# A change to a kernel

A Trainium2 kernel in raw Bass. Each change is traced through the code before it is run; then its result is given, and at the end why.

## The inputs

The reference program's inputs, by name, type and shape:

~~~text
x: float32 [4, 256, 256]
ctx_512: float32 [4, 256, 64]
g_xattn: float32 [1]
g_ffn: float32 [1]
L0_xattn_W0: float32 [8, 64, 32]
L0_xattn_a_self0: float32 [8, 32]
L0_xattn_a_neigh0: float32 [8, 32]
L0_xattn_b0: float32 [8, 32]
L0_xattn_W1: float32 [8, 256, 32]
L0_xattn_a_self1: float32 [8, 32]
L0_xattn_a_neigh1: float32 [8, 32]
L0_xattn_b1: float32 [8, 32]
L0_ffn_w_router: float32 [8, 256]
L0_ffn_wg: float32 [8, 640, 256]
L0_ffn_wu: float32 [8, 640, 256]
L0_ffn_wd: float32 [8, 256, 640]
L0_ffn_sg: float32 [2, 640, 256]
L0_ffn_su: float32 [2, 640, 256]
L0_ffn_sd: float32 [2, 256, 640]
~~~

## The kernel

This version passes the check below. Parts that the changes do not touch are left out, as marked.

~~~python
import itertools
from contextlib import ExitStack
import concourse.bass as bass
from concourse import mybir
F32 = mybir.dt.float32
BF16 = mybir.dt.bfloat16
U32 = mybir.dt.uint32
I32 = mybir.dt.int32
ALU = mybir.AluOpType
ACT = mybir.ActivationFunctionType
AX = mybir.AxisListType
P = 128
B, N, D = 4, 256, 256
F_IN = 64
HEADS, FO = 8, 32
E, NSH, I = 8, 2, 640
T = B * N
HV = N // P
TT = T // P
KC = D // P
IC = I // P
TOPK = 2
SLOT_TILES = TOPK * TT + E - 1
REGION = T + P
REGIONS = E + 1
ROW = D + 8
W_COL, ID_COL = D, D + 1
QUAD = 4
UNITS = HV * HEADS // QUAD
LAYERS = 2
LEAK = 0.2
MASK = 1e10
EPS = 1e-5
BIG = 3.0e38
GU = 2 * I
W_GU, W_DOWN = KC * GU, IC * D
W_EXP = W_GU + W_DOWN
# ... lines 38 to 47 stand in the diff
RING = 3
WEIGHTS_AHEAD = 2
PEELED = 4
ROUTED_LOOPS = (SLOT_TILES - WEIGHTS_AHEAD - PEELED) // SLOTS_IN
N_PARAMS = 2 * LAYERS * D + 2
QUADS = HEADS // QUAD
ORDER = ((0, 0), (1, 0), (2, 0), (0, 1), (3, 0), (1, 1), (2, 1), (3, 1))
STREAM = len(ORDER)
ALL_UNITS = STREAM * UNITS
# ... lines 57 to 64 stand in the diff
    return UNITS * (ORDER.index((n, 1)) + 1) + steps
TURN_X_NORM = {step_after(n, UNITS): n for n in range(PAIR)}
COPY_X_NORM = {step_after(n, UNITS + 1): n for n in range(PAIR)}
CHOOSE = {step_after(n, UNITS + 2 + k): (n, k) for n in range(PAIR) for k in range(2)}
# ... lines 69 to 74 stand in the diff
    if w < FIRST_FILL:
        return ()
    if w < SECOND_FILL:
        first = 2 * (w - FIRST_FILL) - 1
        return tuple((0, s) if 0 <= s < PIECES + len(DOWNS) else None for s in (first, first + 1))
    first = 2 * (w - SECOND_FILL) - 1
# ... lines 81 to 91 stand in the diff
        def bank(name, shape, dt=F32):
            return stack.enter_context(nc.psum_tensor(name, shape, dt))[(slice(None),) * len(shape)]
        def sem(name):
            return stack.enter_context(nc.semaphore(name))
# ... lines 96 to 106 left out
        gate_tanh = sb("gate_tanh", [P, 3, N])
        gate_silu = sb("gate_silu", [P, 3, N])
        y_sb = sb("y_sb", [P, HV, D])
# ... lines 110 to 117 stand in the diff
            for s in shape[1:]:
                n *= s
            n = n if dt == F32 else (n + 1) // 2
            a = scratch_at[0]
            scratch_at[0] = a + n
            assert scratch_at[0] <= E * W_EXP
            v = weights[:, a:a + n]
            if dt != F32:
                v = v.bitcast(dt)
            if len(shape) == 3:
                v = v.rearrange("p (a b) -> p a b", a=shape[1])
            return v
        x_in = [carve([P, HV, D]) if n < PAIR else sb(f"x_in{n}", [P, HV, D]) for n in range(B)]
        spare_in = tile_in.rearrange("p s r -> p (s r)")
        spare_t = tile_t.rearrange("p s k n -> p (s k n)")
        mask = [carve([P, HV, D]) for n in range(PAIR)] + [
            spare_in[:, n * HV * D:(n + 1) * HV * D].rearrange("p (h d) -> p h d", h=HV) for n in range(B - PAIR)]
# ... lines 135 to 145 stand in the diff
        sums = carve([P, PAIR, HV * HEADS])
        o_inv = carve([P, HV * HEADS])
        invb = carve([P, QUADS, N])
# ... lines 149 to 156 left out
        wa_prod = [att_exp] + elu
        a_of = params_sb[:, 0:2 * LAYERS * D].rearrange("p (l s h f) -> p l s h f", l=LAYERS, s=SIDES, h=HEADS)
        gates = params_sb[:, 2 * LAYERS * D:2 * LAYERS * D + 2]
# ... lines 160 to 173 stand in the diff
        ld_ctx = [sem(f"ld_ctx{c}") for c in range(PAIR)]
        ld_shared = sem("ld_shared")
# ... lines 176 to 188 stand in the diff
        sums_inverted, invb_turned, invb_copied = sem("sums_inverted"), sem("invb_turned"), sem("invb_copied")
        h0_ready, h1_ready, h1_turned, h1_read = sem("h0_ready"), sem("h1_ready"), sem("h1_turned"), sem("h1_read")
        ld_bias, bias_ready = sem("ld_bias"), sem("bias_ready")
        x_norm_ready, x_norm_turned, x_norm_copied = sem("x_norm_ready"), sem("x_norm_turned"), sem("x_norm_copied")
        rows_copied, router_ready, router_exped = sem("rows_copied"), sem("router_ready"), sem("router_exped")
        both_ready, ranks_ready, ranks_read = sem("both_ready"), sem("ranks_ready"), sem("ranks_read")
        sent_ready, st_early_rows, st_late_rows = sem("sent_ready"), sem("st_early_rows"), sem("st_late_rows")
        gu_ready, tanh_ready, silu_ready, hid_ready = sem("gu_ready"), sem("tanh_ready"), sem("silu_ready"), sem("hid_ready")
        y_ready, y_saved, st_base = sem("y_ready"), sem("y_saved"), sem("st_base")
        fill_step, st_fill, table_ready = sem("fill_step"), sem("st_fill"), sem("table_ready")
        r_gu, r_tanh, r_silu, r_hid = sem("r_gu"), sem("r_tanh"), sem("r_silu"), sem("r_hid")
        r_y, r_ysb = sem("r_y"), sem("r_ysb")
        r_ld = [sem(f"r_ld{i}") for i in range(SLOTS_IN)]
# ... lines 202 to 209 left out
        before = sb("before", [P, HV * E])
        next_row = sb("next_row", [P, E])
        pos_f = sb("pos_f", [P, TOPK, HV])
        pos = sb("pos", [P, B, TOPK, HV], U32)
        token_id = sb("token_id", [P, HV])
# ... lines 215 to 219 left out
        expert_i = sb("expert_i", [P, SLOT_TILES], I32)
        row_i = sb("row_i", [P, SLOT_TILES], I32)
        ramp_pri = sb("ramp_pri", [P, E])
# ... lines 223 to 229 stand in the diff
        pad_row = sb("pad_row", [P, ROW])
        zero_row = sb("zero_row", [P, D])
        block = stack.enter_context(nc.Block())
        @block.sync
        def _(sp):
            def load_ctx(n):
                sp.dma_start(ctx_sb[n % PAIR][0:F_IN, :], ctx_t[n]).then_inc(ld_ctx[n % PAIR], 16)
            def load_x(n):
                sp.dma_start(x_in[n], x[n * N:(n + 1) * N, :].rearrange("(h p) d -> p h d", p=P)).then_inc(ld_x[n], 16)
            first = LAYERS * D
            sp.dma_start(params_sb[0:F_IN, 0:first],
                         params[0:first].rearrange("(o d) -> o d", o=1).to_broadcast([F_IN, first])).then_inc(ld_params0, 16)
# ... lines 242 to 245 left out
                [P, N_PARAMS - first])).then_inc(ld_params, 16)
            sp.dma_start(w1_sb, w1.rearrange("(k p) n -> p k n", p=P)).then_inc(ld_w1, 16)
            sp.dma_start(bias[:, 0, :], bias_t).then_inc(ld_bias, 16)
# ... lines 249 to 265 stand in the diff
            sp.wait_ge(x_norm_ready, HV * B)
            sp.wait_ge(y_saved, PAIR)
            sp.wait_ge(st_early_rows, 16 * TOPK * HV * PAIR)
# ... lines 269 to 274 stand in the diff
            FULL = SLOT_TILES // SLOTS_IN - 1
            with sp.Fori(1, 1 + FULL) as q:
                for s in range(SLOTS_IN):
                    j = SLOTS_IN * q + s
                    sp.wait_ge(r_add, 16 * (j - SLOTS_IN + 1))
                    load_tile(j, s)
            for j in range(SLOTS_IN * (1 + FULL), SLOT_TILES):
                sp.wait_ge(r_add, 16 * (j - SLOTS_IN + 1))
                load_tile(j, j % SLOTS_IN)
            sp.wait_ge(r_add, 16 * SLOT_TILES)
# ... lines 285 to 311 stand in the diff
            pool.memset(pad_row, 0.0).then_inc(fill_step, 1)
            pool.wait_ge(fill_step, 2)
            pool.iota(pad_row[:, ID_COL:ID_COL + 1].bitcast(I32), pattern=[[0, 1]], base=T,
                      channel_multiplier=1).then_inc(fill_step, 1)
            for n in range(B):
                for k in range(TOPK):
                    pool.memset(rows[n][k][:, :, ID_COL + 1:ROW], 0.0).then_inc(ramp_ready, 1)
# ... lines 319 to 334 left out
            def make_mask(n, c):
                pool.wait_ge(inv_ready, n + 1)
                for half in range(HV):
                    pool.tensor_scalar(mask[n][:, half, :], x_in[n][:, half, :], stats[c][:, half, 6:7], stats[c][:, half, 7:8],
                                       ALU.subtract, ALU.mult).then_inc(mask_step, 1)
                pool.wait_ge(mask_step, HV * (n + 1))
                pool.tensor_scalar(mask[n], mask[n], 1.0, MASK, ALU.subtract, ALU.mult).then_inc(mask_ready, 1)
            for n in range(B):
                power(n, n % PAIR)
                make_mask(n, n % PAIR)
                if n == 1:
                    pool.wait_ge(ld_w1, 16)
                    pool.wait_ge(ld_params, 16)
                    for k in range(KC):
                        pool.tensor_tensor(wa_prod[1 + k].rearrange("p a (h f) -> p a h f", f=FO),
                                           w1_sb[:, k, :].rearrange("p (s h f) -> p s h f", s=1, h=HEADS).to_broadcast([P, SIDES, HEADS, FO]),
# ... lines 351 to 357 stand in the diff
                power(B + n, n % PAIR)
# ... lines 359 to 364 stand in the diff
                pool.sem_inc(pool_passed, 1)
                pool.indirect_dma_start(
                    out=out, out_offset=bass.IndirectOffsetOnAxis(ap=tile_in[:, slot, ID_COL:ID_COL + 1].bitcast(U32), axis=0),
                    in_=y_sb[:, y_slot, :], in_offset=None, compute_op=ALU.add).then_inc(r_add, 16)
# ... lines 369 to 375 left out
        def _(pe):
            def feature_sources(L):
                n, layer = ORDER[L]
                if layer == 0:
# ... lines 380 to 402 stand in the diff
                if L > 0:
                    pe.wait_ge(feat_copied, L)
                if L >= PAIR:
                    pe.wait_ge(invb_copied, L - 1)
                src = feature_sources(L)
                for half in range(HV):
                    for k, (v, w, wa) in enumerate(src):
# ... lines 410 to 434 stand in the diff
                mm.then_inc(probs_turned, 1)
            def weigh(w):
                L, u = w // UNITS, w % UNITS
                half, quad = u // 2, u % 2
                if u == 0:
                    pe.wait_ge(feat_copied, L + 1)
# ... lines 441 to 443 left out
                for m in range(HV):
                    for i in range(QUAD):
                        h = quad * QUAD + i
                        mm = pe.matmul(ps_o[i * FO:(i + 1) * FO, quad * N + half * P:quad * N + (half + 1) * P],
# ... lines 448 to 452 left out
            def turn_rows(src, done):
                for half in range(HV):
                    for k in range(KC):
                        mm = pe.transpose(ps_t[:, (k * HV + half) * P:(k * HV + half + 1) * P],
                                          src[:, half, k * P:(k + 1) * P], ident)
                mm.then_inc(done, 1)
            def spread_inverse(L):
# ... lines 460 to 463 left out
                for quad in range(QUADS):
                    for half in range(HV):
                        a = half * HEADS + quad * QUAD
                        v = inv_wide[:, a:a + QUAD, :].rearrange("p h f -> p (h f)")
                        mm = pe.transpose(ps_f[:, quad * N + half * P:quad * N + (half + 1) * P], v, ident)
                mm.then_inc(invb_turned, 1)
            def turn_h1(L):
                n = ORDER[L][0]
                pe.wait_ge(h1_ready, n + 1)
                for half in range(HV):
                    for quad in range(QUADS):
                        mm = pe.transpose(ps_t[:, half * D + quad * P:half * D + (quad + 1) * P],
# ... lines 476 to 480 left out
            def router(n, dst):
                pe.wait_ge(x_norm_copied, n + 1)
                for half in range(HV):
                    for k in range(KC):
                        mm = pe.matmul(dst[:, half * E:(half + 1) * E], x_norm_t[n % PAIR][:, k, half * P:(half + 1) * P],
# ... lines 486 to 495 left out
            def gate_up(n, i, dst):
                base = SHARED_AT + i // IC * W_GU
                for part, col in enumerate(gate_col(i % IC)):
                    for k in range(KC):
                        a = base + k * GU + col
                        mm = pe.matmul(dst[:, part * N:(part + 1) * N], weights[:, a:a + P],
                                       x_norm_t[n % PAIR][:, k, :], start=(k == 0), stop=(k == KC - 1))
                mm.then_inc(gu_ready, 1)
            def down(n, half, e, dst):
                for i in range(IC):
                    a = SHARED_DOWN_AT + e * W_DOWN + i * D
                    mm = pe.matmul(dst, hid_shared[:, e, i, half * P:(half + 1) * P], weights[:, a:a + D],
                                   start=(e == 0 and i == 0), stop=(e == NSH - 1 and i == IC - 1))
                if half == HV - 1 and e == NSH - 1:
                    mm.then_inc(y_ready, 1)
            def shared_piece(n, i):
                m = PIECES * (n - 1) + i
                if i == 0:
# ... lines 514 to 521 stand in the diff
            def filler(slot):
                n, piece = slot
                if n > 0:
                    shared_piece(n, piece)
                    return
                if piece == 0:
# ... lines 528 to 559 stand in the diff
                        pe.wait_ge(router_exped, 2)
# ... lines 561 to 585 stand in the diff
            def shared_down(n, e, half):
                pe.wait_ge(hid_ready, PIECES * n + IC * (e + 1))
                if e == 0 and half == 0:
                    pe.wait_ge(probs_copied, ALL_UNITS)
# ... lines 590 to 595 left out
            pe.wait_ge(invb_copied, STREAM)
# ... lines 597 to 623 left out
            def turn_in(q, r):
# ... lines 625 to 628 left out
                for k in range(KC):
                    mm = pe.transpose(ps_t[:, k * P:(k + 1) * P], tile_in[:, r % SLOTS_IN, k * P:(k + 1) * P], ident)
                mm.then_inc(r_xt, 1)
            def gate_chunk(q, r, c):
# ... lines 633 to 639 left out
                for i in range(cw // P):
                    for part, col in enumerate(gate_col(c0 // P + i)):
                        for k in range(KC):
                            a = k * GU + col
                            mm = pe.matmul(ps_chunk[c][:, part * cw + i * P:part * cw + (i + 1) * P], ring[r % RING][:, a:a + P],
# ... lines 645 to 649 left out
            def down_tile(q, r):
# ... lines 651 to 655 left out
                for i in range(IC):
                    mm = pe.matmul(ps_o[:, 0:D], hid_t[:, r % 2, i * P:(i + 1) * P],
# ... lines 658 to 678 left out
            pe.wait_ge(y_saved, B)
# ... lines 680 to 684 left out
            for s in range(PEELED + SLOTS_IN * ROUTED_LOOPS, SLOT_TILES + 1):
                step(0, s)
        @block.scalar
# ... lines 688 to 698 stand in the diff
                act.wait_ge(feat_ready, L + 1)
# ... lines 700 to 708 stand in the diff
                for i in range(QUAD):
                    v = logits[:, w % AHEAD, i * N:(i + 1) * N]
                    s = u * QUAD + i
                    ins = act.activation(v, v, ACT.Exp, bias=neg_max[:, w % AHEAD, i:i + 1], scale=-1.0,
                                         accum_out=sums[:, L % PAIR, s:s + 1])
                ins.then_inc(probs_ready, 1)
            def copy_turned(w):
                act.wait_ge(probs_turned, w + 1)
                act.activation(probs_t[:, w % 2, :], ps_pt, ACT.Copy).then_inc(probs_copied, 1)
# ... lines 718 to 722 left out
            def elu_exponent(L):
                act.wait_ge(o_read, L + 1)
                for quad in range(QUADS):
                    ins = act.activation(att_exp[:, quad, :], att[:, quad, :], ACT.Exp, bias=bias_col(0, ORDER[L][1], quad))
                ins.then_inc(exp_ready, 1)
            def copy_x_norm(n):
                act.wait_ge(x_norm_turned, n + 1)
                act.activation(x_norm_t[n % PAIR].rearrange("p k n -> p (k n)"), ps_t, ACT.Copy).then_inc(x_norm_copied, 1)
            def router_exponent(n, src):
# ... lines 732 to 734 left out
                act.activation(router_exp, src[:, 0:HV * E].rearrange("p (a e) -> p a e", a=HV), ACT.Exp, scale=-1.0).then_inc(router_exped, 1)
            def tanh_piece(n, i, s):
                act.wait_ge(gu_ready, PIECES * n + i + 1)
                act.activation(gate_tanh[:, s, :], ps_chunk[s][:, 0:N], ACT.Tanh, scale=0.5).then_inc(tanh_ready, 1)
# ... lines 739 to 755 stand in the diff
                    copy_x_norm(COPY_X_NORM[w])
                if u == 2 and 2 <= L + 1 < STREAM:
                    copy_features(L + 1)
                if w + 1 < ALL_UNITS:
                    exponent(w + 1)
                if slots_now and slots_now[0] and slots_now[0][1] < PIECES:
                    tanh_piece(*slots_now[0], piece_bank(*slots_now[0]))
# ... lines 763 to 768 stand in the diff
                    tanh_piece(*slots_now[1], piece_bank(*slots_now[1]))
                if w == SECOND_FILL:
# ... lines 771 to 826 left out
        def _(dve):
            count = [0]
            def link(ins):
                count[0] += 1
                ins.then_inc(dstep, 1)
# ... lines 832 to 846 stand in the diff
                project(0, F_IN, True)
            def project_second(k):
                dve.wait_ge(prod_ready, k)
                project(k, P, k == KC)
            def row_stats(src, c, nth):
                for half in range(HV):
                    dve.bn_stats(stats[c][:, half, 0:6], src[:, half, :]).then_inc(bn_ready, 1)
                dve.wait_ge(bn_ready, HV * (nth + 1))
                for half in range(HV):
                    ins = dve.bn_aggr(stats[c][:, half, 6:8], stats[c][:, half, 0:6])
                link(ins)
                dve.tensor_scalar(stats[c][:, :, 7:8], stats[c][:, :, 7:8], EPS, None, ALU.add).then_inc(var_ready, 1)
            def mask_stats(n):
                dve.wait_ge(ld_x[n], 16)
# ... lines 861 to 881 stand in the diff
                    ins = dve.tensor_tensor_reduce(v, v, mask[n][:, u // 2, :], -1.0, BIG, ALU.add, ALU.min,
                                                   neg_max[:, w % AHEAD, i:i + 1])
                ins.then_inc(max_ready, 1)
            def invert_sums(L):
                dve.wait_ge(probs_ready, UNITS * (L + 1))
# ... lines 887 to 889 left out
            def divide(L):
# ... lines 891 to 893 left out
                dve.tensor_tensor(att, ps_o.rearrange("p (a n) -> p a n", a=QUADS), invb, ALU.mult).then_inc(o_read, 1)
                dve.wait_ge(o_read, L + 1)
                for quad in range(QUADS):
                    ins = dve.tensor_scalar(elu[c][:, quad, :], att[:, quad, :], bias_col(1, ORDER[L][1], quad),
                                            bias_col(2, ORDER[L][1], quad), ALU.max, ALU.add)
                link(ins)
            def end_elu(L):
                n, layer = ORDER[L]
# ... lines 902 to 927 left out
            def save_base(n, src):
                dve.wait_ge(y_ready, n + 1)
                if n > 0:
                    dve.wait_ge(st_base, 16 * n)
                dve.scalar_tensor_tensor(out=y_sb, in0=src, scalar=tanh_gates[:, 1:2], in1=x_in[n],
                                         op0=ALU.mult, op1=ALU.add).then_inc(y_saved, 1)
# ... lines 934 to 954 left out
            def place(n, src):
# ... lines 956 to 960 left out
                dve.tensor_tensor(next_row, next_row, src[:, HV * E:(HV + 1) * E], ALU.add).then_inc(ranks_read, 1)
                dve.wait_ge(ranks_read, n + 1)
                dve.wait_ge(rows_copied, n + 1)
                for k in range(TOPK):
# ... lines 965 to 968 left out
                    link(dve.tensor_tensor(sel[:, k, :], sel[:, k, :], before, ALU.mult))
                    link(dve.tensor_reduce(pos_f[:, k, :], te(sel[:, k, :]), AX.X, ALU.add))
# ... lines 971 to 976 stand in the diff
                                       ramp_128.rearrange("p (o t) -> p o t", o=1).to_broadcast([P, E, TT]), ALU.is_gt))
                link(dve.tensor_reduce(tiles_r[:, 0, :], ev, AX.X, ALU.add))
# ... lines 979 to 993 left out
                dve.scalar_tensor_tensor(out=row_i, in0=expert_f, scalar=float(REGION), in1=start_r,
                                         op0=ALU.mult, op1=ALU.add).then_inc(table_ready, 1)
            def filled_piece(slot):
                if slot and slot[1] < PIECES:
                    shared_piece(*slot, piece_bank(*slot))
            def tail_piece(n, i):
# ... lines 1000 to 1016 stand in the diff
                    mask_max(w + 3)
                if slots_now:
# ... lines 1019 to 1041 left out
                    choose(*CHOOSE[w])
                if w == PLACE_FIRST:
                    place(0, ps_t)
# ... lines 1045 to 1051 stand in the diff
            place(1, ps_f)
            tail_piece(1, FILLED + 1)
            add_attention(3)
# ... lines 1055 to 1104 left out
def kernel(x, ctx_512, g_xattn, g_ffn, L0_xattn_W0, L0_xattn_a_self0, L0_xattn_a_neigh0, L0_xattn_b0,
# ... lines 1106 to 1135 left out
        "w_shared": np.concatenate([a for part in all_rows(L0_ffn_sg, L0_ffn_su, L0_ffn_sd) for a in part], -1),
    }
    arrays = {n: np.ascontiguousarray(a) for n, a in arrays.items()}
# ... lines 1139 to 1144 stand in the diff
    r = run_bass_kernel_spmd(nc, [arrays], core_ids=[0])
    return r.results[0]["out"][0:T].reshape(B, N, D)
~~~

## The check

Each version is built for the chip and then run in the instruction-level simulator with its race detector on. The run must end, and the outputs must be finite and agree with the reference within bounds. A version can fail by a data race, a semaphore race, a deadlock, NaN or inf, wrong values, a read of memory that it has not written, or a refusal by the build. The simulator fills memory that was never written with NaN and refuses most reads of bytes that still belong to an earlier tile.

## Change 1, to the kernel above

~~~diff
--- before.py
+++ after.py
@@ -38,10 +38,11 @@
 SHARED_AT = E * W_EXP
 SHARED_DOWN_AT = SHARED_AT + NSH * W_GU
 GATE_CHUNKS = ((0, 256), (256, 256), (512, 128))
-PARTS = 3
 SIDES = 2
-PART_ROWS = 32 * PARTS
-RAMPS = 16
+KINDS = 2
+T_ROWS = KINDS * HEADS
+T_AT, S_AT, WA_COLS = SIDES * HEADS, SIDES * HEADS + T_ROWS, SIDES * HEADS + T_ROWS + HEADS
+RAMPS = 17
 PIECES = NSH * IC
 DOWNS = ((0, 0), (0, 1), (1, 0), (1, 1))
 SLOTS_IN = 6
@@ -57,8 +58,6 @@
 LAST = STREAM - 1
 PAIR = 2
 AHEAD = 4
-def layers_before(L, layer):
-    return sum(1 for n, l in ORDER[:max(L, 0)] if l == layer)
 def second_layer(L):
     return 0 <= L < STREAM and ORDER[L][1] == 1
 def step_after(n, steps):
@@ -69,6 +68,14 @@
 PLACE_FIRST = step_after(0, 2 * UNITS + 1)
 def routers_before(w):
     return sum(1 for at in COPY_X_NORM if at < w)
+def layer_of(n, layer):
+    return ORDER.index((n, layer))
+def nodes_at(L):
+    ready = UNITS * (L - 2)
+    if ORDER[L][1] == 1:
+        ready = max(ready, UNITS * (layer_of(ORDER[L][0], 0) + 1) + 2)
+    return ready
+NODES_AT = {nodes_at(L): L for L in range(PAIR, STREAM)}
 FIRST_FILL = step_after(0, UNITS + 1)
 SECOND_FILL = step_after(1, UNITS + 1)
 def filler_slots(w):
@@ -81,11 +88,11 @@
     return tuple((1, s) if s >= 0 else None for s in (first, first + 1))
 FILLED = 2 * (ALL_UNITS - SECOND_FILL) - 1
 def piece_bank(n, i):
-    return (PIECES * (n - 1) + i) % 3 if n > 0 else 0
+    return (PIECES * (n - 1) + i) % 3 if n > 0 else i % 2
 def gate_col(i):
     c0, cw = GATE_CHUNKS[i * P // 256]
     return 2 * c0 + i * P - c0, 2 * c0 + cw + i * P - c0
-def build(nc, x, ctx_t, w0, w1, params, bias_t, w_router, w_routed, w_shared, slots, out):
+def build(nc, x, ctx_t, w0, w1, params, bias_t, w_router, w_routed, w_shared, t_rows, slots, out):
     with ExitStack() as stack:
         def sb(name, shape, dt=F32):
             return stack.enter_context(nc.sbuf_tensor(name, shape, dt))[(slice(None),) * len(shape)]
@@ -110,8 +117,8 @@
         tile_in = sb("tile_in", [P, SLOTS_IN, ROW])
         tile_t = sb("tile_t", [P, 2, KC, P])
         w1_sb = sb("w1_sb", [P, KC, D])
-        wa_sb = sb("wa_sb", [P, 1 + KC, PART_ROWS])
-        LATE = 5
+        wa_sb = sb("wa_sb", [P, 1 + KC, WA_COLS])
+        LATE = 7
         scratch_at = [(E - LATE) * W_EXP]
         def carve(shape, dt=F32):
             n = 1
@@ -135,11 +142,10 @@
         ctx_sb = [carve([P, N]) for c in range(PAIR)]
         w0_sb = carve([P, D])
         params_sb = carve([P, N_PARAMS])
-        pick_self = carve([P, HEADS, N], BF16)
-        pick_neigh = carve([P, HEADS, P], BF16)
+        t_wide = [carve([P, QUADS * KINDS, QUAD * N]) for c in range(PAIR)]
+        t_few = [carve([P, N]) for c in range(PAIR)]
+        s_cols = [carve([P, HV, HEADS]) for c in range(PAIR)]
         feat = [carve([P, HV, D]) for c in range(PAIR)]
-        parts_t = [carve([P, N], BF16) for c in range(PAIR)]
-        rest = carve([P, N])
         logits = carve([P, AHEAD, QUAD * N])
         probs_t = carve([P, 2, QUAD * HV * P])
         neg_max = carve([P, AHEAD, QUAD])
@@ -160,14 +166,15 @@
         def bias_col(kind, layer, quad):
             a = layer * QUADS + quad
             return bias[:, kind, a:a + 1]
-        ps_z = bank("ps_z", [P, 2, 512])
+        ps_c = bank("ps_c", [P, 2, 512])
         ps_pt = bank("ps_pt", [P, QUAD * HV * P])
         ps_y = ps_pt.rearrange("p (h c d) -> p h c d", h=HV, c=PAIR)
         ps_f = bank("ps_f", [P, 512])
         ps_t = bank("ps_t", [P, 512])
         ps_o = bank("ps_o", [P, 512])
-        ps_gu = bank("ps_gu", [P, 512])
-        ps_chunk = (ps_gu, ps_z[:, 0, :], ps_z[:, 1, :])
+        ps_n = bank("ps_n", [P, 512])
+        ps_chunk = (ps_c[:, 0, :], ps_c[:, 1, :], ps_n)
+        ps_wide = (ps_c.rearrange("p a n -> p (a n)"), ps_pt)
         ld_w0, ld_w1, ld_router = sem("ld_w0"), sem("ld_w1"), sem("ld_router")
         ld_params0, ld_params = sem("ld_params0"), sem("ld_params")
         ld_x = [sem(f"ld_x{n}") for n in range(B)]
@@ -176,13 +183,18 @@
         ld_expert = [sem(f"ld_expert{e}") for e in range(E)]
         ring_filled = sem("ring_filled")
         const_step, ident_ready = sem("const_step"), sem("ident_ready")
-        pick8_ready, pick_ready, ramp_ready = sem("pick8_ready"), sem("pick_ready"), sem("ramp_ready")
+        ramp_ready = sem("ramp_ready")
+        wide_ready, wide_copied, wide_scaled = sem("wide_ready"), sem("wide_copied"), sem("wide_scaled")
+        t_ready, t_copied, s_ready, s_copied = sem("t_ready"), sem("t_copied"), sem("s_ready"), sem("s_copied")
+        st_t = sem("st_t")
+        ld_t = [[sem(f"ld_t{c}{quad}") for quad in range(QUADS)] for c in range(PAIR)]
+        pads_ready, st_pads = sem("pads_ready"), sem("st_pads")
         gates_ready, prod_ready, wa_step, wa_ready = sem("gates_ready"), sem("prod_ready"), sem("wa_step"), sem("wa_ready")
         dstep, bn_ready, var_ready, inv_ready, mask_ready = sem("dstep"), sem("bn_ready"), sem("var_ready"), sem("inv_ready"), sem("mask_ready")
         mask_step = sem("mask_step")
         pool_passed = sem("pool_passed")
-        node_scores, feat_ready, feat_copied, parts_ready = sem("node_scores"), sem("feat_ready"), sem("feat_copied"), sem("parts_ready")
-        z_ready, z_copied, bent_ready, max_ready = sem("z_ready"), sem("z_copied"), sem("bent_ready"), sem("max_ready")
+        feat_ready, feat_copied = sem("feat_ready"), sem("feat_copied")
+        bent_ready, max_ready = sem("bent_ready"), sem("max_ready")
         probs_ready, probs_turned = sem("probs_ready"), sem("probs_turned")
         probs_copied = sem("probs_copied")
         o_ready, o_read, exp_ready = sem("o_ready"), sem("o_read"), sem("exp_ready")
@@ -223,7 +235,8 @@
         ramp_region = sb("ramp_region", [P, E])
         ramp_128 = sb("ramp_128", [P, TT])
         ramp_tile = sb("ramp_tile", [P, SLOT_TILES])
-        pick8 = sb("pick8", [P, SIDES, HEADS])
+        pad_pos = sb("pad_pos", [P, E], U32)
+        ramp_row = sb("ramp_row", [P, 1])
         below = sb("below", [P, P], BF16)
         ones_bf = sb("ones_bf", [P, P], BF16)
         minus_half = sb("minus_half", [P, HV])
@@ -249,17 +262,34 @@
             sp.dma_start(router_w, w_router.rearrange("(k p) e -> p k e", p=P)).then_inc(ld_router, 16)
             for n in range(PAIR, B):
                 load_x(n)
-            for n in range(PAIR, B):
-                sp.wait_ge(feat_ready, n - PAIR + 1)
-                load_ctx(n)
+            def spread_rows(L):
+                c = L % PAIR
+                sp.wait_ge(t_copied, L)
+                sp.dma_start(t_rows[L], t_few[c][0:T_ROWS, :]).then_inc(st_t, 16)
+                if L >= PAIR:
+                    sp.wait_ge(max_ready, UNITS * (L - 1))
+                sp.wait_ge(st_t, 16 * L)
+                for quad in range(QUADS):
+                    half = KINDS * QUAD
+                    src = t_rows[L, quad * half:(quad + 1) * half, :].rearrange("(o r) n -> o (r n)", o=1)
+                    sp.dma_start(t_wide[c][:, quad * KINDS:(quad + 1) * KINDS, :].rearrange("p k n -> p (k n)"),
+                                 src.to_broadcast([P, half * N])).then_inc(ld_t[c][quad], 16)
+            sp.wait_ge(feat_ready, 1)
+            load_ctx(2)
+            spread_rows(1)
+            sp.wait_ge(feat_ready, 2)
+            load_ctx(3)
+            spread_rows(2)
             sp.dma_start(weights[:, SHARED_AT:SHARED_AT + NSH * W_EXP], w_shared).then_inc(ld_shared, 16)
+            spread_rows(3)
             sp.wait_ge(fill_step, 3)
             fill = pad_row.rearrange("p (o r) -> p o r", o=1).to_broadcast([P, REGION // P, ROW])
-            for e in range(REGIONS):
-                sp.dma_start(slots[e * REGION:(e + 1) * REGION, :].rearrange("(k p) r -> p k r", p=P), fill).then_inc(st_fill, 16)
+            sp.dma_start(slots[E * REGION:(E + 1) * REGION, :].rearrange("(k p) r -> p k r", p=P), fill).then_inc(st_fill, 16)
             sp.dma_start(out[T:T + P, :], zero_row).then_inc(st_fill, 16)
             for e in range(E - LATE):
                 sp.dma_start(weights[:, e * W_EXP:(e + 1) * W_EXP], w_routed[e]).then_inc(ld_expert[e], 16)
+            for L in range(4, STREAM):
+                spread_rows(L)
             def load_tile(j, slot):
                 row = sp.value_load(row_i[0:1, bass.ds(j, 1)], min_val=0, max_val=REGION * REGIONS - P)
                 sp.dma_start(tile_in[:, slot, :], slots[bass.ds(row, P), :]).then_inc(r_ld[slot], 16)
@@ -269,6 +299,8 @@
             for e in range(E - LATE, E):
                 sp.dma_start(weights[:, e * W_EXP:(e + 1) * W_EXP], w_routed[e]).then_inc(ld_expert[e], 16)
             sp.wait_ge(st_late_rows, 16 * TOPK * HV * (B - PAIR))
+            sp.wait_ge(st_fill, 16 * 2)
+            sp.wait_ge(st_pads, 16 * E)
             sp.wait_ge(table_ready, 1)
             for j in range(SLOTS_IN):
                 load_tile(j, j)
@@ -285,27 +317,18 @@
         @block.gpsimd
         def _(pool):
             pool.memset(ident, 0.0).then_inc(const_step, 1)
-            pool.memset(pick8, 0.0).then_inc(const_step, 1)
             pool.memset(wa_sb, 0.0).then_inc(const_step, 1)
             pool.memset(minus_half, -0.5).then_inc(const_step, 1)
-            pool.wait_ge(const_step, 4)
+            pool.wait_ge(const_step, 3)
             pool.affine_select(out=ident, in_=ident, compare_op=ALU.not_equal, fill=1.0, base=0,
                                pattern=[[-1, P]], channel_multiplier=1).then_inc(ident_ready, 1)
-            for part in range(PARTS):
-                if part > 0:
-                    pool.wait_ge(pick8_ready, SIDES * part)
-                for side in range(SIDES):
-                    v = pick8[:, side, :]
-                    pool.affine_select(out=v, in_=v, compare_op=ALU.not_equal, fill=1.0,
-                                       base=-(32 * part + side * HEADS), pattern=[[-1, HEADS]],
-                                       channel_multiplier=1).then_inc(pick8_ready, 1)
             pool.memset(ones_bf, 1.0).then_inc(ramp_ready, 1)
             pool.memset(below, 1.0).then_inc(const_step, 1)
-            pool.wait_ge(const_step, 5)
+            pool.wait_ge(const_step, 4)
             pool.affine_select(out=below, in_=below, compare_op=ALU.is_gt, fill=0.0, base=0,
                                pattern=[[1, P]], channel_multiplier=-1).then_inc(ramp_ready, 1)
             for ramp, step, first, mult in ((ramp_pri, -1, E, 0), (ramp_128, P, 0, 0), (ramp_tile, 1, 0, 0),
-                                            (ramp_region, REGION, 0, 0), (next_row, REGION, 0, 0), (token_id, P, 0, 1)):
+                                            (ramp_region, REGION, 0, 0), (next_row, REGION, 0, 0), (token_id, P, 0, 1), (ramp_row, 0, 0, 1)):
                 pool.iota(ramp, pattern=[[step, ramp.shape[1]]], base=first, channel_multiplier=mult,
                           allow_small_or_imprecise_dtypes=True).then_inc(ramp_ready, 1)
             pool.memset(zero_row, 0.0).then_inc(fill_step, 1)
@@ -351,7 +374,6 @@
                                            a_of[:, 1], ALU.mult).then_inc(prod_ready, 1)
             for n in range(B):
                 if n == 2:
-                    pool.wait_ge(st_fill, 16 * (REGIONS + 1))
                     send_rows(0)
                 if n == 3:
                     send_rows(1)
@@ -359,6 +381,12 @@
                 copy_rows(n)
             for n in range(PAIR, B):
                 send_rows(n)
+            pool.wait_ge(fill_step, 3)
+            pool.wait_ge(pads_ready, 1)
+            for e in range(E):
+                pool.indirect_dma_start(out=slots, out_offset=bass.IndirectOffsetOnAxis(ap=pad_pos[:, e:e + 1], axis=0),
+                                        in_=pad_row, in_offset=None).then_inc(st_pads, 16)
+            pool.wait_ge(st_fill, 16 * 2)
             pool.wait_ge(st_base, 16 * B)
             def add_tile(j, slot, y_slot):
                 pool.wait_ge(r_ysb, j + 1)
@@ -380,23 +408,37 @@
                     v = ctx_sb[n % PAIR]
                     return [(v[0:F_IN, :], w0_sb[0:F_IN, :], wa_sb[0:F_IN, 0, :])]
                 return [(h0_t[n][:, k, :], w1_sb[:, k, :], wa_sb[:, 1 + k, :]) for k in range(KC)]
-            def score_nodes(L):
+            def sources_ready(L):
                 n, layer = ORDER[L]
                 if layer == 0:
                     pe.wait_ge(ld_ctx[n % PAIR], 16 * (n // PAIR + 1))
                 else:
                     pe.wait_ge(wa_ready, 2)
                     pe.wait_ge(h0_ready, n + 1)
-                if L > 0:
-                    pe.wait_ge(parts_ready, L)
-                if layers_before(L - 2, 1):
-                    pe.wait_ge(h1_read, layers_before(L - 2, 1))
-                if routers_before(UNITS * (L - 1) - 1):
-                    pe.wait_ge(router_exped, routers_before(UNITS * (L - 1) - 1))
+            def neighbour_rows(L):
+                sources_ready(L)
+                if L > 1:
+                    pe.wait_ge(t_copied, L - 1)
                 src = feature_sources(L)
                 for k, (v, w, wa) in enumerate(src):
-                    mm = pe.matmul(ps_t[0:PART_ROWS, 0:N], wa, v, start=(k == 0), stop=(k == len(src) - 1))
-                mm.then_inc(node_scores, 1)
+                    mm = pe.matmul(ps_n[0:T_ROWS, 0:N], wa[:, T_AT:T_AT + T_ROWS], v, start=(k == 0), stop=(k == len(src) - 1))
+                mm.then_inc(t_ready, 1)
+            def self_columns(L):
+                sources_ready(L)
+                if L > 0:
+                    pe.wait_ge(s_copied, L)
+                src = feature_sources(L)
+                for half in range(HV):
+                    for k, (v, w, wa) in enumerate(src):
+                        mm = pe.matmul(ps_n[:, N + half * HEADS:N + (half + 1) * HEADS], v[:, half * P:(half + 1) * P],
+                                       wa[:, S_AT:S_AT + HEADS], start=(k == 0), stop=(k == len(src) - 1))
+                mm.then_inc(s_ready, 1)
+            def first_wide(quad):
+                v, w, wa = feature_sources(0)[0]
+                for i in range(QUAD):
+                    a = T_AT + quad * KINDS * QUAD + i
+                    mm = pe.matmul(ps_wide[quad][:, i * N:(i + 1) * N], wa[:, a:a + 1].to_broadcast([F_IN, P]), v, start=True, stop=True)
+                mm.then_inc(wide_ready, 1)
             def features(L):
                 if ORDER[L][1] == 1:
                     pe.wait_ge(ld_w1, 16)
@@ -410,25 +452,11 @@
                         mm = pe.matmul(ps_f[:, half * D:(half + 1) * D], v[:, half * P:(half + 1) * P], w,
                                        start=(k == 0), stop=(k == len(src) - 1))
                 mm.then_inc(feat_ready, 1)
-            def scores(w):
-                L, u = w // UNITS, w % UNITS
-                half, quad = u // 2, u % 2
-                v = parts_t[L % PAIR]
-                if u == 0:
-                    pe.wait_ge(parts_ready, L + 1)
-                if w > 0:
-                    pe.wait_ge(z_copied, w)
-                for pair in range(QUAD // 2):
-                    h = quad * QUAD + 2 * pair
-                    pe.matmul(ps_z[:, pair, :], v[0:PART_ROWS, half * P:(half + 1) * P],
-                              pick_self[0:PART_ROWS, h:h + 2, :], start=True, stop=False, skip_group_check=True)
-                    for i in range(2):
-                        mm = pe.matmul(ps_z[:, pair, i * N:(i + 1) * N], pick_neigh[0:PART_ROWS, h + i, :],
-                                       v[0:PART_ROWS, :], start=False, stop=True, skip_group_check=True)
-                mm.then_inc(z_ready, 1)
             def turn(w):
                 pe.wait_ge(probs_ready, w + 1)
-                if w > 0:
+                if w == 0:
+                    pe.wait_ge(wide_copied, QUADS)
+                else:
                     pe.wait_ge(probs_copied, w)
                 for i in range(QUAD * HV):
                     mm = pe.transpose(ps_pt[:, i * P:(i + 1) * P], logits[:, w % AHEAD, i * P:(i + 1) * P], ident)
@@ -514,8 +542,9 @@
                     pe.wait_ge(x_norm_copied, n + 1)
                 if m == 0:
                     pe.wait_ge(y_saved, 1)
-                if m == 1:
-                    pe.wait_ge(z_copied, ALL_UNITS)
+                if m == 2:
+                    pe.wait_ge(t_copied, STREAM - 1)
+                    pe.wait_ge(s_copied, STREAM)
                 if m >= 3:
                     pe.wait_ge(hid_ready, PIECES * n + i - 2)
                 gate_up(n, i, ps_chunk[piece_bank(n, i)])
@@ -528,32 +557,30 @@
                     pe.wait_ge(ld_shared, 16)
                     pe.wait_ge(x_norm_copied, n + 1)
                 if piece < PIECES:
-                    if piece > 0:
-                        pe.wait_ge(hid_ready, PIECES * n + piece)
-                    gate_up(n, piece, ps_gu)
+                    if piece >= 2:
+                        pe.wait_ge(hid_ready, PIECES * n + piece - 1)
+                    gate_up(n, piece, ps_chunk[piece_bank(n, piece)])
                 else:
                     half, e = DOWNS[piece - PIECES]
                     if piece == PIECES:
                         pe.wait_ge(hid_ready, PIECES * (n + 1))
-                    down(n, half, e, ps_gu[:, half * D:(half + 1) * D])
+                    down(n, half, e, ps_chunk[0][:, half * D:(half + 1) * D])
             pe.wait_ge(ident_ready, 1)
             pe.wait_ge(ld_w0, 16)
             pe.wait_ge(wa_ready, 1)
-            score_nodes(0)
+            sources_ready(0)
+            first_wide(0)
+            self_columns(0)
+            neighbour_rows(1)
+            first_wide(1)
+            self_columns(1)
             features(0)
-            pe.wait_ge(pick_ready, 2)
-            scores(0)
-            score_nodes(1)
-            scores(1)
-            scores(2)
             features(1)
-            scores(3)
             for w in range(ALL_UNITS):
                 L, u = w // UNITS, w % UNITS
                 slots_now = filler_slots(w)
                 turn(w)
                 if u == 2 and second_layer(L - 1):
-                    pe.wait_ge(parts_ready, min(L + 2, STREAM))
                     if w > PLACE_FIRST:
                         pe.wait_ge(ranks_read, 1)
                     if routers_before(w) > 1:
@@ -561,25 +588,21 @@
                     turn_h1(L - 1)
                 if slots_now and slots_now[0]:
                     filler(slots_now[0])
-                if u != 0 and w + UNITS < ALL_UNITS:
-                    scores(w + UNITS)
                 if w > 0:
                     weigh(w - 1)
+                if w in NODES_AT:
+                    self_columns(NODES_AT[w])
+                    neighbour_rows(NODES_AT[w])
                 if u == 1 and 2 <= L + 1 < STREAM:
                     features(L + 1)
                 if w in COPY_X_NORM:
                     router(COPY_X_NORM[w], ps_t)
                 if w == PLACE_FIRST:
-                    pe.wait_ge(parts_ready, STREAM)
                     ranks(0, ps_t)
                 if slots_now and slots_now[1]:
                     filler(slots_now[1])
                 if u == 3:
                     spread_inverse(L)
-                    if L + 2 < STREAM:
-                        score_nodes(L + 2)
-                if u == 0 and w + UNITS < ALL_UNITS:
-                    scores(w + UNITS)
                 if w in TURN_X_NORM:
                     pe.wait_ge(h1_read, TURN_X_NORM[w] + 1)
                     turn_x_norm(TURN_X_NORM[w])
@@ -688,11 +711,6 @@
         def _(act):
             act.dma_start(w0_sb[0:F_IN, :], w0).then_inc(ld_w0, 16)
             act.dma_start(ctx_sb[0][0:F_IN, :], ctx_t[0]).then_inc(ld_ctx[0], 16)
-            act.wait_ge(pick8_ready, SIDES * PARTS)
-            act.activation(pick_self, pick8[:, 0, :].rearrange("p (h o) -> p h o", o=1).to_broadcast([P, HEADS, N]),
-                           ACT.Copy).then_inc(pick_ready, 1)
-            act.activation(pick_neigh, pick8[:, 1, :].rearrange("p (h o) -> p h o", o=1).to_broadcast([P, HEADS, P]),
-                           ACT.Copy).then_inc(pick_ready, 1)
             act.wait_ge(ld_params, 16)
             act.activation(tanh_gates, gates, ACT.Tanh).then_inc(gates_ready, 1)
             def copy_features(L):
@@ -700,9 +718,19 @@
                 if L >= PAIR:
                     act.wait_ge(o_ready, L - PAIR + 1)
                 act.activation(feat[L % PAIR].rearrange("p a d -> p (a d)"), ps_f, ACT.Copy).then_inc(feat_copied, 1)
-            def copy_scores(w):
-                act.wait_ge(z_ready, w + 1)
-                act.activation(logits[:, w % AHEAD, :], ps_z.rearrange("p a n -> p (a n)"), ACT.Copy).then_inc(z_copied, 1)
+            def copy_first_wide(quad):
+                act.wait_ge(wide_ready, quad + 1)
+                act.activation(t_wide[0][:, KINDS * quad, :], ps_wide[quad], ACT.Copy).then_inc(wide_copied, 1)
+            def copy_self(L):
+                act.wait_ge(s_ready, L + 1)
+                if L >= PAIR:
+                    act.wait_ge(max_ready, UNITS * (L - 1))
+                act.activation(s_cols[L % PAIR].rearrange("p a h -> p (a h)"), ps_n[:, N:N + HV * HEADS], ACT.Copy).then_inc(s_copied, 1)
+            def copy_neighbour(L):
+                act.wait_ge(t_ready, L)
+                if L > PAIR:
+                    act.wait_ge(st_t, 16 * (L - PAIR))
+                act.activation(t_few[L % PAIR][0:T_ROWS, :], ps_n[0:T_ROWS, 0:N], ACT.Copy).then_inc(t_copied, 1)
             def exponent(w):
                 L, u = w // UNITS, w % UNITS
                 act.wait_ge(max_ready, w + 1)
@@ -739,17 +767,17 @@
             def store_base(n):
                 act.wait_ge(y_saved, n + 1)
                 act.dma_start(out[n * N:(n + 1) * N, :].rearrange("(h p) d -> p h d", p=P), y_sb).then_inc(st_base, 16)
+            copy_first_wide(0)
+            copy_self(0)
+            copy_neighbour(1)
+            copy_first_wide(1)
+            copy_self(1)
             copy_features(0)
-            copy_scores(0)
-            copy_scores(1)
             exponent(0)
-            copy_scores(2)
             copy_features(1)
             for w in range(ALL_UNITS):
                 L, u = w // UNITS, w % UNITS
                 slots_now = filler_slots(w)
-                if w + 3 < ALL_UNITS:
-                    copy_scores(w + 3)
                 if u == 0 and L > 0:
                     copy_inverse(L - 1)
                 if w in COPY_X_NORM:
@@ -763,6 +791,9 @@
                 if u == 1 and L > 0:
                     elu_exponent(L - 1)
                 copy_turned(w)
+                if w in NODES_AT:
+                    copy_self(NODES_AT[w])
+                    copy_neighbour(NODES_AT[w])
                 if w in COPY_X_NORM:
                     router_exponent(COPY_X_NORM[w], ps_t)
                 if slots_now and slots_now[1] and slots_now[1][1] < PIECES:
@@ -832,15 +863,20 @@
                 dve.wait_ge(dstep, count[0])
             def project(k, np_, layer_done):
                 prod = wa_prod[k].rearrange("p a b -> p (a b)")[0:np_, :]
-                link(dve.tensor_reduce(wa_sb[0:np_, k, 0:SIDES * HEADS], prod.rearrange("p (s f) -> p s f", f=FO), AX.X, ALU.add))
-                for part in range(1, PARTS):
-                    ins = dve.tensor_copy(wa_sb[0:np_, k, 32 * part:32 * part + SIDES * HEADS], wa_sb[0:np_, k, 0:SIDES * HEADS])
+                wa = wa_sb[0:np_, k, :]
+                link(dve.tensor_reduce(wa[:, 0:SIDES * HEADS], prod.rearrange("p (s f) -> p s f", f=FO), AX.X, ALU.add))
+                own = wa[:, 0:HEADS]
+                neigh = wa[:, HEADS:SIDES * HEADS].rearrange("p (q i) -> p q i", q=QUADS)
+                both = wa[:, T_AT:T_AT + T_ROWS].rearrange("p (q k i) -> p q k i", q=QUADS, k=KINDS)
+                dve.tensor_copy(both[:, :, 0, :], neigh)
+                dve.tensor_scalar(both[:, :, 1, :], neigh, LEAK, None, ALU.mult)
+                ins = dve.tensor_scalar(wa[:, S_AT:S_AT + HEADS], own, 1.0 - LEAK, None, ALU.mult)
                 if layer_done:
                     ins.then_inc(wa_ready, 1)
             def project_first():
                 dve.wait_ge(ld_params0, 16)
                 dve.wait_ge(ld_w0, 16)
-                dve.wait_ge(const_step, 4)
+                dve.wait_ge(const_step, 3)
                 prod = wa_prod[0].rearrange("p a (h f) -> p a h f", f=FO)[0:F_IN]
                 link(dve.tensor_tensor(prod, w0_sb[0:F_IN, :].rearrange("p (s h f) -> p s h f", s=1, h=HEADS).to_broadcast([F_IN, SIDES, HEADS, FO]),
                                        a_of[0:F_IN, 0], ALU.mult))
@@ -861,21 +897,31 @@
                 if n >= PAIR:
                     dve.wait_ge(mask_ready, n - PAIR + 1)
                 row_stats(x_in[n], n % PAIR, n)
-            def split_scores(L):
-                dve.wait_ge(node_scores, L + 1)
-                v, z = parts_t[L % PAIR], ps_t[0:PART_ROWS, 0:N]
-                link(dve.tensor_copy(v[0:PART_ROWS, :], z))
-                link(dve.tensor_tensor(rest[0:PART_ROWS, :], z, v[0:PART_ROWS, :], ALU.subtract))
-                link(dve.tensor_copy(v[0:64, :], rest[0:64, :]))
-                dve.tensor_tensor(v[0:32, :], rest[0:32, :], v[0:32, :], ALU.subtract).then_inc(parts_ready, 1)
+            def scale_first_wide(quad):
+                dve.wait_ge(wide_copied, quad + 1)
+                dve.tensor_scalar(t_wide[0][:, KINDS * quad + 1, :], t_wide[0][:, KINDS * quad, :], LEAK, None, ALU.mult
+                                  ).then_inc(wide_scaled, 1)
             def mask_max(w):
                 L, u = w // UNITS, w % UNITS
                 n, layer = ORDER[L]
+                half, quad, c = u // 2, u % 2, L % PAIR
+                if w >= AHEAD:
+                    dve.wait_ge(probs_turned, w - AHEAD + 1)
+                if u == 0:
+                    dve.wait_ge(s_copied, L + 1)
+                if L == 0:
+                    dve.wait_ge(wide_scaled, quad + 1)
+                else:
+                    dve.wait_ge(ld_t[c][quad], 16 * ((L + 1) // PAIR if c else L // PAIR))
+                for i in range(QUAD):
+                    h = quad * QUAD + i
+                    ins = dve.scalar_tensor_tensor(out=logits[:, w % AHEAD, i * N:(i + 1) * N],
+                                                   in0=t_wide[c][:, KINDS * quad, i * N:(i + 1) * N],
+                                                   scalar=s_cols[c][:, half, h:h + 1],
+                                                   in1=t_wide[c][:, KINDS * quad + 1, i * N:(i + 1) * N], op0=ALU.add, op1=ALU.max)
+                ins.then_inc(bent_ready, 1)
                 if u == 0 and layer == 0:
                     dve.wait_ge(mask_ready, n + 1)
-                dve.wait_ge(z_copied, w + 1)
-                z = logits[:, w % AHEAD, :]
-                dve.scalar_tensor_tensor(out=z, in0=z, scalar=LEAK, in1=z, op0=ALU.mult, op1=ALU.max).then_inc(bent_ready, 1)
                 dve.wait_ge(bent_ready, w + 1)
                 for i in range(QUAD):
                     v = logits[:, w % AHEAD, i * N:(i + 1) * N]
@@ -971,6 +1017,7 @@
                 link(dve.tensor_scalar(token_id, token_id, float(N), None, ALU.add))
                 dve.tensor_copy(pos[:, n, :, :], pos_f).then_inc(sent_ready, 1)
             def make_table():
+                dve.tensor_tensor(pad_pos, next_row, ramp_row.to_broadcast([P, E]), ALU.add).then_inc(pads_ready, 1)
                 ev = cmp_r[:, 0:E * TT].rearrange("p (e t) -> p e t", e=E)
                 link(dve.tensor_tensor(fill_r, next_row, ramp_region, ALU.subtract))
                 link(dve.tensor_tensor(ev, fill_r.rearrange("p (e o) -> p e o", o=1).to_broadcast([P, E, TT]),
@@ -1000,17 +1047,15 @@
                 shared_piece(n, i, piece_bank(n, i))
             project_first()
             mask_stats(0)
-            split_scores(0)
+            scale_first_wide(0)
             mask_max(0)
             mask_stats(1)
+            scale_first_wide(1)
             mask_max(1)
-            split_scores(1)
             mask_max(2)
             for w in range(ALL_UNITS):
                 L, u = w // UNITS, w % UNITS
                 slots_now = filler_slots(w)
-                if u == 0 and 2 <= L + 1 < STREAM:
-                    split_scores(L + 1)
                 if u == 3:
                     invert_sums(L)
                 if w + 3 < ALL_UNITS:
@@ -1045,7 +1090,7 @@
                 if slots_now:
                     filled_piece(slots_now[1])
                 if w == SECOND_FILL - 1:
-                    save_base(0, ps_gu.rearrange("p (h d) -> p h d", h=HV))
+                    save_base(0, ps_chunk[0].rearrange("p (h d) -> p h d", h=HV))
             divide(LAST)
             tail_piece(1, FILLED)
             end_elu(LAST)
@@ -1139,6 +1184,7 @@
     nc = bacc.Bacc("TRN2", target_bir_lowering=False, num_devices=1)
     args = {n: nc.dram_tensor(n, a.shape, mybir.dt.from_np(a.dtype), kind="ExternalInput").ap()
             for n, a in arrays.items()}
+    args["t_rows"] = nc.dram_tensor("t_rows", (STREAM, T_ROWS, N), mybir.dt.float32, kind="Internal").ap()
     args["slots"] = nc.dram_tensor("slots", (REGIONS * REGION, ROW), mybir.dt.float32, kind="Internal").ap()
     args["out"] = nc.dram_tensor("out", (T + P, D), mybir.dt.float32, kind="ExternalOutput").ap()
     build(nc, **args)
~~~

### Trace

1. The hunks, in order.
 - Constants: `WA_COLS` = 40 (`T_AT` 16, `S_AT` 32), `RAMPS` 17, `NODES_AT`, and `piece_bank` = i % 2 for n = 0.
 - Carving: `LATE` = 7; `t_wide`, `t_few` and `s_cols` replace `pick_*`, `parts_t` and `rest`.
 - PSUM: `ps_c` (2 banks) and `ps_n` replace `ps_z` and `ps_gu`.
 - Semaphores: `wide_*`, `t_*`, `s_*`, `st_t`, `ld_t`, `pads_ready` and `st_pads` arrive.
 - SP: `spread_rows`, shorter fill of `slots`, two more waits before the tile loads.
 - Pool: `pick8` removed, `ramp_row` added, pad scatter added, `st_fill` wait moved after `send_rows`.
 - PE: `neighbour_rows`, `self_columns` and `first_wide` replace `score_nodes` and `scores`.
 - ACT: `copy_first_wide`, `copy_self`, `copy_neighbour`.
 - DVE: `project`, `scale_first_wide`, rewritten `mask_max`, `pad_pos`.
 - Host: DRAM tensor `t_rows`.

2. Space. `W_EXP` = 2560 + 1280 = 3840 floats. Scratch now spans 7 × 3840 = 26880, formerly 19200. Removed carves: 1024 + 512 + 256 + 256 = 2048. Added: 2 × 4096 + 2 × 256 + 2 × 16 = 8736. The old total was at most 19200, so the new one is at most 25888. PSUM: 2 + 2 + 1 + 1 + 1 + 1 = 8 banks. It fits.

3. Does the larger scratch collide with an expert load? Early loads cover e = 0 only, floats 0 to 3839, below the scratch start. Experts 1 to 7 wait for `x_norm_ready` 8, `y_saved` 2 and the early rows. The last attention score use precedes the last x_norm. Closed for the new buffers.

4. Counts. `const_step`: ident, wa_sb and minus_half make 3, then below makes 4; Pool's two waits and DVE's wait for 3 agree. `ramp_ready`: ones_bf, below, seven iotas, eight row memsets = 17 = `RAMPS`.

5. Values. `both` is ordered (quad, kind, i), so rows 8q to 8q+3 are t and 8q+4 to 8q+7 are 0.2t. `spread_rows` copies eight rows of 256 into two rows of 1024, matching `KINDS * quad` and `+ 1`. `mask_max` forms max(t + 0.8s, 0.2t), which is leaky(s + t) minus 0.2s, constant along a softmax row. `first_wide` takes column `T_AT + 8*quad + i`, the plain t; DVE scales the second kind. The values agree.

6. `NODES_AT`: L=2 gives 0; L=3 gives max(4, 6) = 6; L=4 gives 8; L=5 gives max(12, 10) = 12; L=6 gives 16; L=7 gives max(20, 22) = 22. No key repeats. Could ACT hang in `copy_self(L)`, which waits for `max_ready` UNITS*(L-1)? At w=12, L=5 needs 16, from `mask_max(15)` at DVE trip 12, needing `probs_turned` 12 from PE trip 11. At w=0, L=2 needs 4, from `mask_max(3)` in trip 0. At w=22, L=7 needs 24, made at trip 20. SP reaches `spread_rows(2)` after `t_copied` 2 in trip 0, and `mask_max(8)` needs it at trip 5. No cycle shows in printed lines.

7. Counts of `ld_t`: c=1 expects 16 × (L+1)/2, so L=1 16 and L=7 64; c=0 expects 16 × L/2, so L=2 16 and L=6 48. Reuse of `t_wide[c]` waits for the `max_ready` of L-2. `st_t` is waited to 16L before another store can start, so counts do not mix.

8. `first_wide(1)` fills `ps_pt`; `turn(0)` waits `wide_copied` 2. `logits` slot w % 4 waits `probs_turned` w-3, so PE has read unit w-4. Filler banks: piece i >= 2 waits `hid_ready` i-1, the piece two back. `ps_n` as chunk 2 waits `t_copied` 7 and `s_copied` 8. These close.

9. Padding. Region e gets 128 rows from `next_row`, enough for the last tile, inside T + 128; region 8 is filled whole. SP waits `st_pads` 128 before loading tiles. `send_rows` is no longer behind `st_fill`, but its rows lie in regions 0 to 7 and the plain fill covers region 8. Real addresses are disjoint; only a check that took an indirect write as covering all of `slots` would object.

10. `ps_n` during scoring. One bank holds t in `[0:T_ROWS, 0:N]` and s in columns N to N+15. What separates PE's write of one part from ACT's read of the other? In the prologue, `self_columns(0)` ends with `mm.then_inc(s_ready, 1)`, and ACT may begin `copy_self(0)`, reading `ps_n[:, N:N + HV * HEADS]` on all 128 partitions. PE's next call is `neighbour_rows(1)`: `sources_ready(1)` waits a context load, and `if L > 1:` skips the `t_copied` wait. Its matmul writes partitions 0 to 15 of the same bank. It has no `s_copied` wait.

11. The pattern repeats. `self_columns(1)` waits `s_copied` 1, which ACT gives before `copy_neighbour(1)`, so that read may overlap the write of columns N onward. At w=0, `self_columns(2)` raises `s_ready` to 3; `neighbour_rows(2)` waits `t_copied` 1, already met, and writes while `copy_self(2)` may read. Trips 6, 8, 12, 16 and 22 repeat this. Bytes are disjoint, but the Trainium skill's PSUM page says a TensorE write and a ScalarE read of one bank and quadrant collide even at disjoint columns, and that the hardware does not arbitrate. Quadrant 0 is shared. No printed wait orders the pair.

12. Weighing. Space, counts, reuse and values close. The remaining fault is the unordered PE write and ACT read of `ps_n`, first met in the prologue and repeated in the stream. It fails if the race check works by bank; a check by bytes alone would let it pass. Second is the `slots` fill beside indirect writes, disjoint in address. The forecast is a data race through a PSUM bank conflict.

Verdict before the run: it fails with a data race (chance of passing: 42 in 100).

### Result

The version failed with a data race.

~~~text
PsumBankConflict: PSUM bank conflict (core 0): Activation READ(ps_n) and the earlier PE WRITE(ps_n) both use PSUM bank 7, partitions 0-31, and nothing orders them: the earlier instruction is PE instruction #7 and engine Activation is only synchronized with PE instructions through #6.
Prior Instruction I-722 :  PE Matmult wait:S[ld_ctx1]>=16 out=[dt.float32@ps_n_set:[[512, 16], [1, 256]]] in=[dt.float32@weights_set+6144:[[38400, 64], [1, 256]], dt.float32@wa_sb_set+16:[[120, 64], [1, 16]]] start_tensor_calc=True stop_tensor_calc=True tile_size=(64, 32) tile_position=(0, 0)  update:S[t_ready]++1
Current Instruction I-3329 : ACT Activation wait:S[s_ready]>=1 out=[dt.float32@weights_set+16386:[[38400, 128], [1, 16]]] in=[dt.float32@ps_n_set+256:[[512, 128], [1, 16]], 0, 1, 0] func=ActivationFunctionType.Copy  update:S[s_copied]++1
~~~

## Why change 1 failed

Another version passed the same check. Against the failing version (the hunks that bear on the fault; one other is left out):

~~~diff
--- before.py
+++ after.py
@@ -415,24 +415,21 @@
                 else:
                     pe.wait_ge(wa_ready, 2)
                     pe.wait_ge(h0_ready, n + 1)
-            def neighbour_rows(L):
-                sources_ready(L)
-                if L > 1:
-                    pe.wait_ge(t_copied, L - 1)
-                src = feature_sources(L)
-                for k, (v, w, wa) in enumerate(src):
-                    mm = pe.matmul(ps_n[0:T_ROWS, 0:N], wa[:, T_AT:T_AT + T_ROWS], v, start=(k == 0), stop=(k == len(src) - 1))
-                mm.then_inc(t_ready, 1)
-            def self_columns(L):
+            def nodes(L):
                 sources_ready(L)
                 if L > 0:
                     pe.wait_ge(s_copied, L)
+                if L > 1:
+                    pe.wait_ge(t_copied, L - 1)
                 src = feature_sources(L)
                 for half in range(HV):
                     for k, (v, w, wa) in enumerate(src):
                         mm = pe.matmul(ps_n[:, N + half * HEADS:N + (half + 1) * HEADS], v[:, half * P:(half + 1) * P],
                                        wa[:, S_AT:S_AT + HEADS], start=(k == 0), stop=(k == len(src) - 1))
-                mm.then_inc(s_ready, 1)
+                if L > 0:
+                    for k, (v, w, wa) in enumerate(src):
+                        mm = pe.matmul(ps_n[0:T_ROWS, 0:N], wa[:, T_AT:T_AT + T_ROWS], v, start=(k == 0), stop=(k == len(src) - 1))
+                mm.then_inc(nodes_ready, 1)
             def first_wide(quad):
                 v, w, wa = feature_sources(0)[0]
                 for i in range(QUAD):
@@ -570,10 +567,9 @@
             pe.wait_ge(wa_ready, 1)
             sources_ready(0)
             first_wide(0)
-            self_columns(0)
-            neighbour_rows(1)
+            nodes(0)
             first_wide(1)
-            self_columns(1)
+            nodes(1)
             features(0)
             features(1)
             for w in range(ALL_UNITS):
@@ -591,8 +587,7 @@
                 if w > 0:
                     weigh(w - 1)
                 if w in NODES_AT:
-                    self_columns(NODES_AT[w])
-                    neighbour_rows(NODES_AT[w])
+                    nodes(NODES_AT[w])
                 if u == 1 and 2 <= L + 1 < STREAM:
                     features(L + 1)
                 if w in COPY_X_NORM:
@@ -721,16 +716,15 @@
             def copy_first_wide(quad):
                 act.wait_ge(wide_ready, quad + 1)
                 act.activation(t_wide[0][:, KINDS * quad, :], ps_wide[quad], ACT.Copy).then_inc(wide_copied, 1)
-            def copy_self(L):
-                act.wait_ge(s_ready, L + 1)
+            def copy_nodes(L):
+                act.wait_ge(nodes_ready, L + 1)
                 if L >= PAIR:
                     act.wait_ge(max_ready, UNITS * (L - 1))
                 act.activation(s_cols[L % PAIR].rearrange("p a h -> p (a h)"), ps_n[:, N:N + HV * HEADS], ACT.Copy).then_inc(s_copied, 1)
-            def copy_neighbour(L):
-                act.wait_ge(t_ready, L)
                 if L > PAIR:
                     act.wait_ge(st_t, 16 * (L - PAIR))
-                act.activation(t_few[L % PAIR][0:T_ROWS, :], ps_n[0:T_ROWS, 0:N], ACT.Copy).then_inc(t_copied, 1)
+                if L > 0:
+                    act.activation(t_few[L % PAIR][0:T_ROWS, :], ps_n[0:T_ROWS, 0:N], ACT.Copy).then_inc(t_copied, 1)
             def exponent(w):
                 L, u = w // UNITS, w % UNITS
                 act.wait_ge(max_ready, w + 1)
@@ -768,10 +762,9 @@
                 act.wait_ge(y_saved, n + 1)
                 act.dma_start(out[n * N:(n + 1) * N, :].rearrange("(h p) d -> p h d", p=P), y_sb).then_inc(st_base, 16)
             copy_first_wide(0)
-            copy_self(0)
-            copy_neighbour(1)
+            copy_nodes(0)
             copy_first_wide(1)
-            copy_self(1)
+            copy_nodes(1)
             copy_features(0)
             exponent(0)
             copy_features(1)
@@ -792,8 +785,7 @@
                     elu_exponent(L - 1)
                 copy_turned(w)
                 if w in NODES_AT:
-                    copy_self(NODES_AT[w])
-                    copy_neighbour(NODES_AT[w])
+                    copy_nodes(NODES_AT[w])
                 if w in COPY_X_NORM:
                     router_exponent(COPY_X_NORM[w], ps_t)
                 if slots_now and slots_now[1] and slots_now[1][1] < PIECES:
~~~

`ps_n` is one PSUM bank that holds t in `[0:T_ROWS, 0:N]` and s from column N. In the prologue PE issues four matmuls in `first_wide(0)`, two in `self_columns(0)`, then one in `neighbour_rows(1)`: the seventh, PE #7 of the message. The sixth raises `s_ready`, so ACT's `copy_self(0)` may start reading columns 256 to 271 on 128 partitions. `neighbour_rows(1)` waits only for `ld_ctx1`, because `if L > 1:` skips `t_copied`, and no `s_copied` wait stands there. It writes partitions 0 to 15 of bank 7 while ACT is known to be past only #6.

The bytes are disjoint. The deciding rule, bank by 32-partition quadrant, is in the message ("PSUM bank 7, partitions 0-31") and in the Trainium skill's PSUM page.

The repair cures it. `nodes(L)` waits for both `s_copied` L and `t_copied` L-1 before any write, writes both parts (for L = 0 the s part alone), and raises `nodes_ready` once on the last matmul. `copy_nodes` reads only after that.

A chip run was not made. The PSUM page says a TensorE write and a ScalarE read meeting in one bank and quadrant raise `PSUM_COLLISION`, mostly with wrong read data, at disjoint columns too, so a run on a chip is harmed whenever the two overlap in time.

The trace in hindsight. Step 10 decided it: it names the same pair as the message, `copy_self(0)` reading while `neighbour_rows(1)` writes, and the missing wait.



The result settles step 12's doubt: the check does work by bank, not by bytes alone. The second doubt, the plain fill of `slots` beside indirect writes, stands unchanged in the version that passed, so the simulator accepts it. Step 3's close rests partly on left-out lines that raise `x_norm_ready`, and step 9's on left-out lines of `send_rows` and `place`.

To carry over. When two results with separate ready semaphores are packed into one PSUM bank, check that every TensorE write to either part is ordered against the other engine's read of each part in the shared quadrant, whichever comes first, even at disjoint columns.
